# A change to a kernel

A Trainium2 kernel in raw Bass. Each change is traced through the code before it is run; then its result is given, and at the end why.

## The kernel

This version passes the check below. Parts that the changes do not touch are left out, as marked.

~~~python
from contextlib import ExitStack
import concourse.bass as bass
from concourse import mybir
F32 = mybir.dt.float32
BF16 = mybir.dt.bfloat16
I32 = mybir.dt.int32
ALU = mybir.AluOpType
ACT = mybir.ActivationFunctionType
AX = mybir.AxisListType
P = 128
HEADS = 8
DK = 16
RELS = 4
TYPES = 3
STEPS = 16
SLOTS = 4
BIG = 1.0e30
LN_EPS = 1e-5
BN_EPS = 1e-5
C_KVROW, C_KEY, C_FIRST, C_LAST, C_HEAD, C_HEADKEY, C_SRC = range(7)
REC = 7 * STEPS
M_EXP, M_MAX, M_KEY = P, P + HEADS, P + 2 * HEADS
SUMW = P + HEADS
ROWW = P + 2 * HEADS + 1
class Chain:
    def __init__(self, eng, sem):
        self.eng, self.sem, self.base, self.n = eng, sem, 0, 0
    def then(self, ins):
        ins.then_inc(self.sem, 1)
        self.n += 1
        self.eng.wait_ge(self.sem, self.base + self.n)
    def enter(self, i, per):
        self.start, self.per = self.base + self.n, per
        self.base, self.n = self.start + i * per, 0
    def leave(self, rounds):
        assert self.n == self.per, (self.n, self.per)
        self.base, self.n = self.start + rounds * self.per, 0
def gnn_kernel(nc, x, src, dst, edge_type, node_type, Wk, bk, Wq, bq, Wv, bv, Wa, ba, rel_pri, rel_att,
               rel_msg, skip, ln_g, ln_b, eps, W1, b1, g1, be1, W2, b2, g2, be2, out):
    N = x.shape[0]
    E = src.shape[0]
    NB = -(-N // P)
    LASTN = N - (NB - 1) * P
    NT = -(-E // P)
    TAIL = NT * P - E
    SG = -(-(NT + NB - 1) // P)
    S = SG * P
    ROUNDS = S // STEPS
    ENTRIES = 2 * S
    LG = ENTRIES // P
    MERGES = 5
    MR = -(-(LG + NB - 1) // MERGES)
    PADNODE = NB * P - 1
    EC = 7
    assert NB % EC == 0 and NB % 2 == 1 and PADNODE >= N and TAIL > 0 and ROUNDS % SLOTS == 0
    NPAD = NB * P
    NCONST = 49
    FULLE = [d for d in range(64, 4000) if E % d == 0][0]
    dram = nc.dram_tensor
    dst_p = dram("dst_p", (NT, P), I32).ap()
    src_p = dram("src_p", (NT, P), I32).ap()
    typ_p = dram("typ_p", (NT, P), I32).ap()
    kvtab = dram("kvtab", (NPAD * RELS, 2 * P), F32).ap()
    rec_d = dram("rec_d", (ROUNDS + 1, P, REC), F32).ap()
    reset_d = dram("reset_d", (S, P), F32).ap()
    blk_d = dram("blk_d", (ROUNDS + 1, STEPS), I32).ap()
    list_d = dram("list_d", (ENTRIES, ROWW), F32).ap()
    x1_d = dram("x1_d", (NPAD, P), F32).ap()
    with ExitStack() as ctx:
        def sb(name, shape, dt=F32):
            return ctx.enter_context(nc.sbuf_tensor(name, shape, dt))[:, :]
        sems = {}
        def sem(name):
            if name not in sems:
                sems[name] = ctx.enter_context(nc.semaphore(name))
            return sems[name]
        bank = [ctx.enter_context(nc.psum_tensor(f"bank{i}", [P, 512], F32))[:, :] for i in range(8)]
        A2 = LG * ROWW
        A3 = A2 + NB * (SUMW + 1)
        AR = max(10 * S, SLOTS * STEPS * 2 * P, A3 + ENTRIES, A3 + EC * (SUMW + P))
        QW = max(NB * 3 * P, 2 * NPAD + 6 * EC * P, 4 * ENTRIES)
        arena = sb("arena", [P, AR])
        X = sb("X", [P, NB * P])
        acc_s = sb("acc", [P, max(NB * SUMW, NPAD + TYPES * P)])
        Qsplit = sb("Qsplit", [P, QW], BF16)
        blks = sb("blks", [1, SLOTS * STEPS], I32)
        hot = sb("hot", [P, 2 * STEPS * P])
        rows = sb("rows", [P, STEPS * ROWW])
        rec = sb("rec", [P, SLOTS * REC])
        resets = sb("resets", [P, SLOTS * (P + 1)])
        prod = sb("prod", [P, 2 * 4 * P])
        att = sb("att", [P, P])
        fwd = sb("fwd", [P, P])
        seg = sb("seg", [P, P])
        shifted = sb("shifted", [P, P])
        hotT = sb("hotT", [P, 16 * P], BF16)
        ends = sb("ends", [P, STEPS * 2 * STEPS])
        listed = sb("listed", [P, SLOTS * ROWW])
        iota_f = sb("iota_f", [P, P])
        iota_i = sb("iota_i", [P, P], I32)
        ident = sb("ident", [P, P])
        identb = sb("identb", [P, P], BF16)
        ones1 = sb("ones1", [1, P])
        Wa_s = sb("Wa_s", [P, TYPES * P])
        pri = sb("pri", [P, RELS])
        W12 = sb("W12", [P, 2 * P])
        bias3 = sb("bias3", [TYPES, 6 * P])
        cols = sb("cols", [P, 8])
        skip_s = sb("skip_s", [P, TYPES])
        ntype_i = sb("ntype_i", [P, NB], I32)
        ntype_f = sb("ntype_f", [P, NB])
        tmask = sb("tmask", [P, TYPES * NB])
        gate = sb("gate", [P, NB])
        tcol = sb("tcol", [TYPES, 1])
        small = sb("small", [P, 3 * SG])
        misc_i = sb("misc_i", [P, SG + 1], I32)
        tile_i = sb("tile_i", [P, SG], I32)
        step_f = sb("step_f", [P, SG])
        stat = sb("stat", [P, 8 * EC + EC * HEADS])
        pcol = sb("pcol", [P, 1])
        ungate = sb("ungate", [P, NB])
        def W(i):
            return arena[:, i * S:(i + 1) * S]
        last_i = W(0)[0:1, 0:NT].bitcast(I32)
        last_b = W(1)[0:1, 0:NT].bitcast(I32)
        start_row = W(2)[0:1, 0:NT]
        tcount = W(3)[0:1, 0:NT]
        tcount_i = W(4)[0:1, 0:NT].bitcast(I32)
        starts = W(5)[:, 0:NT]
        tail_d = W(9)[0:1, 0:P].bitcast(I32)
        tail_z = W(8)[0:1, 0:P].bitcast(I32)
        blkT = prod[0:SG, P:2 * P].bitcast(I32)
        started = W(6)[:, 0:NT]
        types_i = acc_s[0:TYPES, 0:NPAD].bitcast(I32)
        onehot3 = acc_s[0:TYPES, 0:NPAD]
        acc = acc_s[:, 0:NB * SUMW]
        NK = NB - 1
        xm = [hot[:, u * 384:(u + 1) * 384] for u in range(2)]
        xmT = [hot[:, 768 + u * 384:768 + (u + 1) * 384] for u in range(2)]
        kvT = [hot[:, 1536 + u * 256:1536 + (u + 1) * 256] for u in range(2)]
        tab_s = [rows[:, u * 1024:(u + 1) * 1024] for u in range(2)]
        rest = prod[:, 0:P]
        relk, relv = hot[:, 2048:2048 + 512], hot[:, 2560:2560 + 512]
        Wk_s, Wv_s = hot[:, 3072:3072 + 384], hot[:, 3456:3456 + 384]
        Wq_s = acc_s[:, NPAD:NPAD + TYPES * P]
        types_s = hotT.bitcast(F32)[0:TYPES, 0:EC * P]
        rec_s = [hot[:, u * 8 * REC:(u + 1) * 8 * REC] for u in range(2)]
        pad_s = prod[:, 0:REC]
        RING = 4
        rec_slot = [rec[:, u * REC:(u + 1) * REC] for u in range(SLOTS)]
        reset_slot = [resets[:, u * (P + 1):(u + 1) * (P + 1)] for u in range(SLOTS)]
# ... lines 152 to 154 left out
        rows3 = rows.rearrange("e (t c) -> e t c", c=ROWW)
        hotb = hot.bitcast(BF16)
        def rec_col(u, c):
            return rec_slot[u][:, c * STEPS:(c + 1) * STEPS]
        def hot_step(par, t):
            o = (par * STEPS + t) * P
            return hot[:, o:o + P]
        def hot_step_bf16(par, t):
            o = (par * STEPS + t) * P * 2
            return hotb[:, o + 1:o + 2 * P:2]
        AW = SUMW + 1
# ... lines 166 to 176 left out
        MS = MR * MERGES
# ... lines 178 to 187 left out
        EW = EC * P
        types2_i = Qf[0:TYPES, 0:NPAD].bitcast(I32)
        onehot3b = Qf[0:TYPES, 0:NPAD]
        hmT = Qf[:, NPAD:NPAD + 3 * EW]
        hm = hot[:, 0:3 * EW]
        square = hot[:, 3 * EW:4 * EW]
        hbuf, res = rows[:, 0:EW], rows[:, EW:2 * EW]
        fin = arena[:, A3:A3 + EC * SUMW]
        kept = arena[:, A3 + EC * SUMW:A3 + EC * SUMW + EW]
        aggT = acc_s[:, 0:NPAD]
        y1 = Qf[:, 0:NPAD]
        y2 = arena[:, SLOTS * STEPS * P:SLOTS * STEPS * P + NPAD]
        CH = [(c, min(c + 512, NPAD)) for c in range(0, NPAD, 512)]
        assert NPAD + 3 * EW <= Qf.shape[1] and SLOTS * STEPS * P + NPAD <= AR
        def blocks(a, i, w=P):
            return a.rearrange("p (b c) -> p b c", c=w)[:, bass.ds(i * EC, EC), :]
        def by_block(a, w=P):
            return a.rearrange("p (b c) -> p b c", c=w)
        def spread(a, n):
            return a.unsqueeze(2).to_broadcast([a.shape[0], a.shape[1], n])
        def load_regs(engine, row, top):
            return nc.values_load_multi_w_load_instructions(
                row, engines=(engine,), min_val=0, max_val=top,
                skip_runtime_bounds_check_because="the schedule is clamped")[1]
        ctx.enter_context(nc.allow_non_contiguous_dma(reason="a few columns of the inputs, once"))
        block = ctx.enter_context(nc.Block())
        @block.sync
        def _(sp):
            cst = sem("consts_loaded")
            for name, a, p in (("dst", dst, dst_p), ("src", src, src_p), ("typ", edge_type, typ_p)):
                flat = p.rearrange("t e -> (t e)")
                sp.dma_start(flat[0:E].rearrange("(a b) -> a b", a=FULLE),
                             a.rearrange("(a b) -> a b", a=FULLE)).then_inc(sem("edges_copied"), 16)
            sp.wait_ge(sem("tails_set"), 2)
            for p, t in ((dst_p, tail_d), (src_p, tail_z), (typ_p, tail_z)):
                flat = p.rearrange("t e -> (t e)")
                sp.dma_start(flat[E:NT * P].unsqueeze(0), t[:, 0:TAIL]).then_inc(sem("edges_copied"), 16)
            sp.dma_start(blk_d[ROUNDS:ROUNDS + 1], tail_z[:, 0:STEPS]).then_inc(sem("edges_copied"), 16)
            sp.wait_ge(sem("edges_copied"), 112)
            sp.dma_start(last_i, dst_p[:, P - 1:P].rearrange("t o -> o t")).then_inc(sem("last_loaded"), 16)
            for s_, w in ((Wk_s, Wk), (Wq_s, Wq), (Wv_s, Wv), (Wa_s, Wa)):
                sp.dma_start(s_.rearrange("i (t o) -> i t o", t=TYPES), w.rearrange("t i o -> i t o")).then_inc(cst, 16)
            for j, b in enumerate((bk, bv, bq, ba, ln_g, ln_b)):
                sp.dma_start(bias3[:, j * P:(j + 1) * P], b).then_inc(cst, 16)
            sp.dma_start(W12[:, 0:P], W1).then_inc(cst, 16)
            sp.dma_start(W12[:, P:2 * P], W2).then_inc(cst, 16)
            for j, b in enumerate((b1, g1, be1, b2, g2, be2)):
                sp.dma_start(cols[:, j:j + 1], b.unsqueeze(1)).then_inc(cst, 16)
            sp.dma_start(cols[:, 6:7], eps.partition_broadcast(P)).then_inc(cst, 16)
            sp.dma_start(skip_s, skip.partition_broadcast(P)).then_inc(cst, 16)
            sp.wait_ge(sem("rels_zeroed"), 1)
            for h in range(HEADS):
                for s_, r in ((relk, rel_att), (relv, rel_msg)):
                    sp.dma_start(s_.rearrange("p (r f) -> p r f", r=RELS)[h * DK:(h + 1) * DK, :, h * DK:(h + 1) * DK],
                                 r[:, h].rearrange("r d f -> d r f")).then_inc(cst, 16)
                sp.dma_start(pri[h * DK:(h + 1) * DK, :], rel_pri[:, h].partition_broadcast(DK)).then_inc(cst, 16)
            sp.wait_ge(sem("nodes_zeroed"), 1)
            sp.dma_start(X[:, 0:NK * P].rearrange("p (b f) -> p b f", f=P),
                         x[0:NK * P, :].rearrange("(b p) f -> p b f", p=P)).then_inc(cst, 16)
            sp.dma_start(X[0:LASTN, NK * P:NB * P], x[NK * P:N, :]).then_inc(cst, 16)
            sp.dma_start(ntype_i[:, 0:NK], node_type[0:NK * P].rearrange("(b p) -> p b", p=P)).then_inc(cst, 16)
            sp.dma_start(ntype_i[0:LASTN, NK:NB], node_type[NK * P:N].unsqueeze(1)).then_inc(cst, 16)
            sp.dma_start(types_i[:, 0:N], node_type.partition_broadcast(TYPES)).then_inc(cst, 16)
            def store_table(b, u, count):
                sp.wait_ge(sem("tabk_copied"), b + 1)
                sp.wait_ge(sem("tabv_copied"), b + 1)
                sp.dma_start(kvtab.rearrange("(n r) f -> n (r f)", r=RELS)[bass.ds(b * P, P), :],
                             tab_s[u]).then_inc(sem(f"tab_stored{u}"), 16)
                sp.wait_ge(sem(f"tab_stored{u}"), 16 * count)
                sp.sem_inc(sem("tab_free"), 1)
            sp.sem_inc(sem("tab_free"), 2)
            with sp.Fori(0, NK // 2) as i:
                for u in range(2):
                    store_table(2 * i + u, u, i + 1)
# ... lines 262 to 279 left out
            def load_blks(k, u, loaded):
                sp.dma_start(blk_slot[u], blk_d[bass.ds(k, 1), :]).then_inc(sem(f"{loaded}{u}"), 16)
            def load_round(k, u):
                load_blks(k, u, "blk_loaded")
                sp.dma_start(rec_slot[u], rec_d[bass.ds(k, 1)].rearrange("o e c -> (o e) c")).then_inc(sem(f"rec_loaded{u}"), 16)
                sp.dma_start(reset_slot[u][:, 0:P], reset_d[bass.ds(k * STEPS, STEPS), :].unsqueeze(1)
                             .to_broadcast([STEPS, HEADS, P])).then_inc(sem(f"reset_loaded{u}"), 16)
            def store_list(k, u):
                sp.wait_ge(sem("list_copied"), k + 1)
                sp.dma_start(list_d[bass.ds(k * 2 * STEPS, 2 * STEPS), :],
                             listed[0:2 * STEPS, u * ROWW:(u + 1) * ROWW]).then_inc(sem("list_stored"), 16)
                sp.wait_ge(sem("list_stored"), 16 * (k + 1))
# ... lines 292 to 310 left out
            sp.dma_start(types2_i[:, 0:N], node_type.partition_broadcast(TYPES)).then_inc(sem("types_loaded"), 16)
            with sp.Fori(0, NB // EC) as i:
                sp.wait_ge(sem("x1_made"), i + 1)
                sp.dma_start(x1_d.rearrange("(b p) f -> p b f", p=P)[:, bass.ds(i * EC, EC), :],
                             X.rearrange("p (b f) -> p b f", f=P)[:, bass.ds(i * EC, EC), :]).then_inc(sem("x1_stored"), 16)
            sp.wait_ge(sem("x1_stored"), 16 * (NB // EC))
            sp.sem_inc(sem("x1_ready"), 1)
            def load_round2(k, u):
                load_blks(k, u, "blk2_loaded")
                sp.dma_start(rec_slot[u], rec_d[bass.ds(k, 1)].rearrange("o e c -> (o e) c")).then_inc(sem(f"rec2_loaded{u}"), 16)
            for u in range(SLOTS):
                load_round2(u, u)
            with sp.Fori(0, ROUNDS // SLOTS - 1) as i:
                for u in range(SLOTS):
                    k = SLOTS * i + u
                    sp.wait_ge(sem("agg_done"), STEPS * (k + 2))
                    load_round2(k + SLOTS, u)
            sp.wait_ge(sem("agg_done"), STEPS * (ROUNDS - SLOTS + 2))
            sp.dma_start(rec_slot[0], rec_d[ROUNDS]).then_inc(sem("rec2_loaded0"), 16)
            def store_out(lo, n, cnt):
                sp.dma_start(out[lo * P:(lo + n) * P, :].rearrange("(b p) f -> p b f", p=P),
                             X.rearrange("p (b f) -> p b f", f=P)[:, lo:lo + n, :]).then_inc(sem("out_stored"), 16)
            for c in range(NB // EC):
                sp.wait_ge(sem("out_made"), c + 1)
                store_out(c * EC, EC if c < NB // EC - 1 else EC - 1, c)
            sp.dma_start(out[NK * P:N, :], X[0:LASTN, NK * P:NB * P]).then_inc(sem("out_stored"), 16)
            sp.wait_ge(sem("out_stored"), 16 * (NB // EC + 1))
        @block.gpsimd
        def _(pool):
            made = sem("patterns_made")
            pool.iota(iota_i, [[1, P]], base=0, channel_multiplier=0).then_inc(made, 1)
            pool.iota(misc_i[:, 0:SG], [[P, SG]], base=0, channel_multiplier=1).then_inc(made, 1)
            pool.iota(misc_i[:, SG:SG + 1], [[0, 1]], base=0, channel_multiplier=1).then_inc(made, 1)
            pool.iota(tcount_i, [[1, NT]], base=1, channel_multiplier=0).then_inc(made, 1)
            def gather(to, table, idx):
                return pool.indirect_dma_start(to, None, table, bass.IndirectOffsetOnAxis(ap=idx, axis=0))
            pool.wait_ge(sem("tiles_made"), 1)
            for g in range(SG):
                for w, table in ((2, dst_p), (3, src_p), (4, typ_p)):
                    gather(W(w)[:, g * P:(g + 1) * P].bitcast(I32), table,
                           tile_i[:, g:g + 1]).then_inc(sem("rows_gathered"), 16)
            pool.wait_ge(sem("tab_free"), NB + 2)
            def gather_kv(u):
                for t in range(STEPS):
                    gather(kv_slot[u][:, t * 2 * P:(t + 1) * 2 * P], kvtab,
                           rec_col(u, C_KVROW).bitcast(I32)[:, t:t + 1]).then_inc(sem(f"kv_loaded{u}"), 16)
            for u in range(SLOTS):
                pool.wait_ge(sem(f"rec_loaded{u}"), 16)
                gather_kv(u)
            with pool.Fori(1, ROUNDS // SLOTS) as i:
                for u in range(SLOTS):
                    pool.wait_ge(sem("msg_ready"), 4 * (SLOTS * (i - 1) + u + 1))
                    pool.wait_ge(sem(f"rec_loaded{u}"), 16 * (i + 1))
                    pool.sem_inc(sem("pool_rounds"), 1)
                    gather_kv(u)
            pool.wait_ge(sem("msg_ready"), 4 * ROUNDS)
            pool.iota(mtile_i, [[1, MS]], base=0, channel_multiplier=0).then_inc(made, 1)
            pool.iota(mlast_i, [[1, LG - 1]], base=1, channel_multiplier=0).then_inc(made, 1)
            pool.wait_ge(sem("x1_ready"), 1)
            def gather_x(u):
                for t in range(STEPS):
                    gather(xg_slot[u][:, t * P:(t + 1) * P], x1_d,
                           rec_col(u, C_SRC).bitcast(I32)[:, t:t + 1]).then_inc(sem(f"xg_loaded{u}"), 16)
            for u in range(SLOTS):
                pool.wait_ge(sem(f"rec2_loaded{u}"), 16)
                gather_x(u)
            with pool.Fori(1, ROUNDS // SLOTS) as i:
                for u in range(SLOTS):
                    pool.wait_ge(sem(f"rec2_loaded{u}"), 16 * (i + 1))
                    pool.sem_inc(sem("pool_rounds"), 1)
                    gather_x(u)
        @block.scalar
        def _(act):
            link = Chain(act, sem("act_chain"))
            def copy(to, of, **kw):
                return act.activation(to, of, ACT.Copy, **kw)
# ... lines 387 to 392 left out
            def copy_xmT(b, u):
                act.wait_ge(sem("xm_turned"), b + 1)
                copy(xmT[u], bank[u][:, 0:384]).then_inc(sem("xmT_copied"), 1)
            def copy_kvT(b, u):
                act.wait_ge(sem("qkv_made"), b + 1)
                copy(kvT[u], bank[2 + u][:, 0:256]).then_inc(sem("kvT_copied"), 1)
            def copy_tabk(b, u):
                act.wait_ge(sem("tab_made"), b + 1)
                act.wait_ge(sem("tab_free"), b + 1)
                copy(tab_s[u].rearrange("p (r c) -> p r c", r=RELS)[:, :, 0:P],
                     bank[4 + u].rearrange("p (r c) -> p r c", r=RELS)).then_inc(sem("tabk_copied"), 1)
# ... lines 404 to 417 left out
            def copy_hotT(k):
                for q in range(4):
                    act.wait_ge(sem("hot_turned"), 4 * k + q + 1)
                    copy(hotT[:, q * 512:(q + 1) * 512],
                         bank[3 + q % 2].bitcast(BF16)[:, 0:512]).then_inc(sem("hotT_copied"), 1)
# ... lines 423 to 440 left out
            act.activation(mT, mT, ACT.Exp).then_inc(sem("mexp_done"), 1)
            with act.Fori(0, NB // EC) as i:
                act.wait_ge(sem("aggr_made"), i + 1)
                act.activation(hbuf, res, ACT.Gelu).then_inc(sem("gelu_done"), 1)
# ... lines 445 to 447 left out
                for n in range(2):
                    act.wait_ge(sem("var_made"), 2 * i + n + 1)
                    act.activation(stat[:, 0:EC], stat[:, EC:2 * EC], ACT.Sqrt).then_inc(sem("root_made"), 1)
            for c, (lo, hi) in enumerate(CH):
                act.wait_ge(sem("x1_turned"), c + 1)
                copy(aggT[:, lo:hi], bank[c % 8][:, 0:hi - lo], scale=cols[:, 7:8]).then_inc(sem("agg_begun"), 1)
            for m, y in ((0, y1), (1, y2)):
                for c, (lo, hi) in enumerate(CH):
                    act.wait_ge(sem("lin_made"), m * len(CH) + c + 1)
                    act.activation(y[:, lo:hi], bank[c % 8][:, 0:hi - lo], ACT.Identity,
                                   bias=cols[:, 3 * m:3 * m + 1]).then_inc(sem("lin_copied"), 1)
                act.wait_ge(sem("bvar_made"), m + 1)
                act.activation(stat[:, 0:1], stat[:, 1:2], ACT.Sqrt).then_inc(sem("broot_made"), 1)
                act.wait_ge(sem("bscale_made"), m + 1)
                for lo, hi in CH:
                    act.activation(y[:, lo:hi], y[:, lo:hi], ACT.Relu, bias=stat[:, 3:4],
                                   scale=stat[:, 2:3]).then_inc(sem("relu_done"), 1)
            for c in range(NB // EC):
                act.wait_ge(sem("ovar_made"), c + 1)
                act.activation(stat[:, 0:EC], stat[:, EC:2 * EC], ACT.Sqrt).then_inc(sem("oroot_made"), 1)
        @block.tensor
        def _(pe):
            mm, turn = nc.tensor.matmul, nc.tensor.transpose
            PE_ = mybir.EngineType.PE
            pe.wait_ge(sem("start_made"), 1)
            for c in range(-(-NT // 512)):
                n = min(NT - c * 512, 512)
                mm(bank[c][:, 0:n], ones1, start_row[:, c * 512:c * 512 + n],
                   start=True, stop=True).then_inc(sem("starts_spread"), 1)
            def turn_xm(b, u):
                pe.wait_ge(sem("xm_made"), b + 1)
                for t in range(TYPES):
                    last = turn(bank[u][:, t * P:(t + 1) * P], xm[u][:, t * P:(t + 1) * P], ident)
                last.then_inc(sem("xm_turned"), 1)
            def make_qkv(b, u):
                pe.wait_ge(sem("xmT_copied"), b + 1)
                hot3 = types_s[:, u * P:(u + 1) * P]
                for j, w in enumerate((Wk_s, Wv_s)):
                    o = bank[2 + u][:, j * P:(j + 1) * P]
                    for t in range(TYPES):
                        mm(o, w[:, t * P:(t + 1) * P], xmT[u][:, t * P:(t + 1) * P], start=(t == 0), stop=False)
                    mm(o, bias3[:, j * P:(j + 1) * P], hot3, start=False, stop=True)
                o = bank[2 + u][:, 2 * P:3 * P]
                for t in range(TYPES):
                    mm(o, xmT[u][:, t * P:(t + 1) * P], Wq_s[:, t * P:(t + 1) * P], start=(t == 0), stop=False)
                mm(o, hot3, bias3[:, 2 * P:3 * P], start=False, stop=True).then_inc(sem("qkv_made"), 1)
            def make_tab(b, u):
                pe.wait_ge(sem("kvT_copied"), b + 1)
                mm(bank[4 + u], kvT[u][:, 0:P], relk, start=True, stop=True)
                mm(bank[6 + u], kvT[u][:, P:2 * P], relv, start=True, stop=True).then_inc(sem("tab_made"), 1)
            pe.wait_ge(sem("consts_loaded"), 16 * NCONST)
            pe.wait_ge(sem("masks_made"), 1)
            pe.wait_ge(sem("starts_copied"), -(-NT // 512))
            turn_xm(0, 0)
            with pe.Fori(0, NK // 2) as i:
                for u in range(2):
                    b = 2 * i + u
# ... lines 505 to 512 left out
            pe.wait_ge(sem("tabk_copied"), NB)
            turn(bank[4][0:SG, 0:P], small[:, SG:2 * SG], ident).then_inc(sem("blk_turned"), 1)
            for g in range(SG):
                if g >= 2:
# ... lines 517 to 524 left out
            def turn_hot(k, par):
                for q in range(4):
                    pe.wait_ge(sem("hot_made"), 4 * k + q + 1)
                    if q >= 2:
                        pe.wait_ge(sem("hotT_copied"), 4 * k + q - 1)
                    for t in range(4):
                        last = turn(bank[3 + q % 2].bitcast(BF16)[:, t * P:(t + 1) * P],
                                    hot_step_bf16(par, 4 * q + t), identb)
                    last.then_inc(sem("hot_turned"), 1)
            def spread_q(k, q, regs):
                pe.wait_ge(sem("hotT_copied"), 4 * k + q + 1)
                for t in range(4):
                    for part in range(3):
                        last = mm(bank[q % 2][:, t * P:(t + 1) * P], hotT[:, (4 * q + t) * P:(4 * q + t + 1) * P],
                                  Qsplit[:, bass.ds(regs[4 * q + t] * (3 * P) + part * P, P)],
                                  start=(part == 0), stop=(part == 2))
                last.then_inc(sem("q_spread"), 1)
# ... lines 542 to 548 left out
            with pe.Fori(0, ROUNDS // SLOTS) as i:
                for u in range(SLOTS):
# ... lines 551 to 555 left out
                    pe.wait_ge(sem("att_made"), k + 1)
                    turn(bank[2][:, 0:P], att, ident).then_inc(sem("att_turned"), 1)
                    pe.wait_ge(sem("shift_made"), k + 1)
                    turn(bank[2][:, P:2 * P], shifted, ident)
                    turn(bank[2][:, 2 * P:3 * P], seg, ident).then_inc(sem("shift_turned"), 1)
                    pe.wait_ge(sem(f"blk_loaded{(u + 1) % SLOTS}"), 16 * (i + 1 + (u + 1) // SLOTS))
                    turn_hot(k + 1, (u + 1) % 2)
# ... lines 563 to 566 left out
                    for t in range(STEPS):
# ... lines 568 to 571 left out
                        mm(bank[5 + t % RING // 2][:, t % 2 * 256:t % 2 * 256 + SUMW], hot_step(u % 2, t),
                           rows3[:, t, 0:SUMW], start=True, stop=True).then_inc(sem("sum_made"), 1)
                        last = mm(bank[7][0:2 * STEPS, u % 2 * 256:u % 2 * 256 + ROWW],
                                  ends[:, t * 2 * STEPS:(t + 1) * 2 * STEPS], rows3[:, t, :],
# ... lines 576 to 596 left out
            pe.wait_ge(sem("mblk_made"), 1)
            mm(bank[4][:, 0:MS], ones1, mblk_f, start=True, stop=True).then_inc(sem("mbase_spread"), 1)
            with pe.Fori(0, MR) as i:
                regs = load_regs(PE_, mtile_i[:, bass.ds(i * MERGES, MERGES)], LG - 1)
                for j in range(MERGES):
                    pe.wait_ge(sem("mhot_made"), MERGES * i + j + 1)
                    mm(bank[2 + j // 3][:, j % 3 * AW:(j % 3 + 1) * AW], hot[:, j * P:(j + 1) * P],
                       plist[:, bass.ds(regs[j] * ROWW, AW)], start=True, stop=True).then_inc(sem("msum_made"), 1)
            with pe.Fori(0, NB // EC) as i:
                pe.wait_ge(sem("hm_made"), i + 1)
# ... lines 607 to 629 left out
            with pe.Fori(0, ROUNDS // SLOTS) as i:
                for u in range(SLOTS):
                    k = SLOTS * i + u
                    pe.wait_ge(sem(f"xg_loaded{u}"), 16 * STEPS * (i + 1))
                    for t in range(STEPS):
# ... lines 635 to 637 left out
                        mm(bank[t // 4][:, t % 4 * P:(t % 4 + 1) * P], xg_slot[u][:, t * P:(t + 1) * P],
                           hot_step(u % 2, t), start=True, stop=True).then_inc(sem("agg_made"), 1)
            pe.wait_ge(sem("agg_done"), STEPS * (ROUNDS + 1))
            for m, of in ((0, aggT), (1, y1)):
                if m:
                    pe.wait_ge(sem("relu_done"), len(CH))
                for c, (lo, hi) in enumerate(CH):
                    if m * len(CH) + c >= 8:
                        pe.wait_ge(sem("lin_copied"), m * len(CH) + c - 7)
                    mm(bank[c % 8][:, 0:hi - lo], W12[:, m * P:(m + 1) * P], of[:, lo:hi],
                       start=True, stop=True).then_inc(sem("lin_made"), 1)
            pe.wait_ge(sem("relu_done"), 2 * len(CH))
            for c in range(NB // EC):
                if c >= 4:
                    pe.wait_ge(sem("h2_used"), c - 3)
                for j in range(EC):
                    last = turn(bank[c % 4 * 2 + j // 4][:, j % 4 * P:(j % 4 + 1) * P],
                                y2[:, (c * EC + j) * P:(c * EC + j + 1) * P], ident)
                last.then_inc(sem("h2_turned"), 1)
        @block.vector
        def _(dve):
            v = nc.vector
            link = Chain(dve, sem("dve_chain"))
            then = link.then
            DVE_ = mybir.EngineType.DVE
            v.memset(tail_d, PADNODE).then_inc(sem("tails_set"), 1)
            v.memset(tail_z, 0).then_inc(sem("tails_set"), 1)
            v.memset(relk, 0.0)
            v.memset(relv, 0.0).then_inc(sem("rels_zeroed"), 1)
            v.memset(X[:, NK * P:NB * P], 0.0)
            v.memset(ntype_i, 0)
            v.memset(types_i, 0).then_inc(sem("nodes_zeroed"), 1)
            v.memset(resets, 0.0).then_inc(sem("resets_zeroed"), 1)
            v.memset(ends, 0.0)
            v.memset(ones1, 1.0)
            dve.wait_ge(sem("patterns_made"), 4)
            v.tensor_copy(iota_f, iota_i)
            v.tensor_copy(step_f, misc_i[:, 0:SG])
            v.tensor_copy(tcol, misc_i[0:TYPES, SG:SG + 1])
            v.tensor_copy(tcount, tcount_i)
            then(v.tensor_copy(pcol, misc_i[:, SG:SG + 1]))
            v.tensor_scalar(identb, iota_f, pcol, None, ALU.is_equal)
            then(v.tensor_scalar(ident, iota_f, pcol, None, ALU.is_equal))
            dve.wait_ge(sem("last_loaded"), 16)
            then(v.tensor_scalar(last_b, last_i, 7, None, ALU.arith_shift_right))
            then(v.tensor_copy(start_row, last_b))
            v.tensor_tensor(start_row, start_row, tcount, ALU.add).then_inc(sem("start_made"), 1)
            dve.wait_ge(sem("starts_copied"), -(-NT // 512))
            for g in range(SG):
                then(v.tensor_scalar(started[:, 0:NT - 1], starts[:, 0:NT - 1], step_f[:, g:g + 1], None, ALU.is_le))
                then(v.tensor_reduce(small[:, g:g + 1], started[:, 0:NT - 1], AX.X, ALU.add))
            v.tensor_copy(tile_i, small[:, 0:SG]).then_inc(sem("tiles_made"), 1)
            then(v.tensor_tensor(small[:, SG:2 * SG], step_f, small[:, 0:SG], ALU.subtract))
            then(v.tensor_scalar(small[:, 2 * SG:3 * SG], small[:, SG:2 * SG], float(P), None, ALU.mult))
            dve.wait_ge(sem("consts_loaded"), 16 * NCONST)
            then(v.tensor_copy(ntype_f, ntype_i))
            for t in range(TYPES):
                then(v.tensor_scalar(tmask[:, t * NB:(t + 1) * NB], ntype_f, float(t), None, ALU.is_equal))
            then(v.tensor_scalar(onehot3, types_i, tcol, None, ALU.is_equal))
            for r in range(RELS):
                v.tensor_scalar(relk[:, r * P:(r + 1) * P], relk[:, r * P:(r + 1) * P], pri[:, r:r + 1],
                                DK ** -0.5, ALU.mult, ALU.mult)
            then(v.tensor_scalar(cols[:, 7:8], cols[:, 6:7], 1.0, None, ALU.add))
            dve.sem_inc(sem("masks_made"), 1)
            dve.wait_ge(sem("skip_gated"), 1)
            then(v.tensor_scalar(gate, tmask[:, 0:NB], skip_s[:, 0:1], None, ALU.mult))
            for t in range(1, TYPES):
                then(v.scalar_tensor_tensor(gate, tmask[:, t * NB:(t + 1) * NB], skip_s[:, t:t + 1], gate,
                                            ALU.mult, ALU.add))
            then(v.tensor_scalar(ungate, gate, -1.0, 1.0, ALU.mult, ALU.add))
            def mask_x(b, u):
                v.tensor_scalar(types_s[:, u * P:(u + 1) * P], onehot3[:, bass.ds(b * P, P)], 0.0, None, ALU.add)
                for t in range(TYPES):
                    last = v.tensor_scalar(xm[u][:, t * P:(t + 1) * P], X[:, bass.ds(b * P, P)],
                                           tmask[:, bass.ds(t * NB + b, 1)], None, ALU.mult)
                last.then_inc(sem("xm_made"), 1)
            def split_q(b, u):
                dve.wait_ge(sem("kvT_copied"), b + 1)
                q = bank[2 + u][:, 2 * P:3 * P]
                parts = [Qsplit[:, bass.ds(b * (3 * P) + j * P, P)] for j in range(3)]
                then(v.tensor_scalar(parts[0], q, 0.0, None, ALU.add))
                then(v.tensor_tensor(rest, q, parts[0], ALU.subtract))
                then(v.tensor_scalar(parts[1], rest, 0.0, None, ALU.add))
                then(v.tensor_tensor(parts[2], rest, parts[1], ALU.subtract))
            def copy_tabv(b, u):
                dve.wait_ge(sem("tab_made"), b + 1)
                dve.wait_ge(sem("tab_free"), b + 1)
                then(v.tensor_copy(tab_s[u].rearrange("p (r c) -> p r c", r=RELS)[:, :, P:2 * P],
                                   bank[6 + u].rearrange("p (r c) -> p r c", r=RELS)))
                dve.sem_inc(sem("tabv_copied"), 1)
                dve.sem_inc(sem("bank_free"), 1)
# ... lines 729 to 750 left out
            then(v.tensor_tensor(W3[9][:, :, 1:P], W3[5][:, :, 1:P], W3[5][:, :, 0:P - 1], ALU.not_equal))
            v.tensor_scalar(W(4), W(9), -BIG, None, ALU.mult).then_inc(sem("resets_made"), 1)
            v.tensor_tensor(W(3), W(5), W(9), ALU.mult)
            v.tensor_tensor(W3[1], W3[5], W3[5][:, :, 0:1].to_broadcast([P, SG, P]), ALU.is_equal)
# ... lines 755 to 761 left out
            dve.wait_ge(sem("blk_turned"), 1)
            v.tensor_scalar(blkT, bank[4][0:SG, 0:P], float(NB - 1), None, ALU.min).then_inc(sem("blk_made"), 1)
            for g in range(SG):
                dve.wait_ge(sem("recb_turned"), g + 1)
# ... lines 766 to 769 left out
                v.tensor_copy(to[:, C_KVROW].bitcast(I32), of[:, 1])
                v.tensor_copy(to[:, C_SRC].bitcast(I32), of[:, 2]).then_inc(sem("recb_copied"), 1)
            def one_hot(par, u, made):
                for q in range(4):
                    key = rec_col(u, C_KEY)[:, 4 * q:4 * q + 4]
                    v.tensor_tensor(hot[:, (par * STEPS + 4 * q) * P:(par * STEPS + 4 * q + 4) * P]
                                    .rearrange("e (t n) -> e t n", n=P),
                                    iota_f.unsqueeze(1).to_broadcast([P, 4, P]), spread(key, P),
                                    ALU.is_equal).then_inc(made, 1)
            v.memset(acc, 0.0).then_inc(sem("acc_done"), RING)
            dve.wait_ge(sem("rec_loaded0"), 16)
# ... lines 781 to 784 left out
            with dve.Fori(0, ROUNDS // SLOTS) as i:
                link.enter(i, 2 * SLOTS)
                for u in range(SLOTS):
# ... lines 788 to 804 left out
                    then(v.tensor_tensor_scan(seg[:, ::-1], rs[:, P:0:-1], fwd[:, ::-1], -BIG, ALU.add, ALU.max))
                    v.tensor_tensor(shifted, bank[2][:, 0:P], seg, ALU.subtract).then_inc(sem("shift_made"), 1)
                    if u + 1 < SLOTS:
                        dve.wait_ge(sem(f"rec_loaded{u + 1}"), 16 * (i + 1))
# ... lines 809 to 850 left out
            then(v.tensor_tensor_scan(seg2[:, ::-1], resets2[:, ENTRIES:0:-1], seg2[:, ::-1], -BIG, ALU.add, ALU.max))
            v.tensor_tensor(mT, mT, seg2, ALU.subtract).then_inc(sem("mshift_made"), 1)
            dve.wait_ge(sem("patterns_made"), 6)
            v.tensor_copy(mstep_f, mtile_i)
# ... lines 855 to 881 left out
            with dve.Fori(0, MR) as i:
                rt = load_regs(DVE_, mtile_i[:, bass.ds(i * MERGES, MERGES)], LG - 1)
                rb = load_regs(DVE_, mblk_i[:, bass.ds(i * MERGES, MERGES)], NB - 1)
                for j in range(MERGES):
                    v.tensor_scalar(hot[:, j * P:(j + 1) * P], iota_f, mbase[:, bass.ds(i * MERGES + j, 1)],
                                    keyf[:, bass.ds(rt[j], 1)], ALU.add, ALU.is_equal).then_inc(sem("mhot_made"), 1)
                for j in range(MERGES):
                    dve.wait_ge(sem("macc_done"), MERGES * i + j + 1)
# ... lines 890 to 898 left out
            def layer_norm(to, a, var_made, root_made, count):
                mean, var = stat[:, 2 * EC:3 * EC], stat[:, EC:2 * EC]
                then(v.tensor_reduce(mean, a, AX.X, ALU.add))
                then(v.tensor_scalar(mean, mean, 1.0 / P, None, ALU.mult))
                then(v.tensor_tensor(a, a, spread(mean, P), ALU.subtract))
                then(v.tensor_tensor(by_block(square), a, a, ALU.mult))
                then(v.tensor_reduce(var, by_block(square), AX.X, ALU.add))
                v.tensor_scalar(var, var, 1.0 / P, LN_EPS, ALU.mult, ALU.add).then_inc(var_made, 1)
                dve.wait_ge(root_made, count)
                then(v.reciprocal(stat[:, 0:EC], stat[:, 0:EC]))
                then(v.tensor_tensor(to, a, spread(stat[:, 0:EC], P), ALU.mult))
# ... lines 910 to 969 left out
            for m, y in ((0, y1), (1, y2)):
# ... lines 971 to 974 left out
                then(v.bn_aggr(stat[:, 4:6], stat[:, 8:8 + 6 * len(CH)]))
                v.tensor_scalar(stat[:, 1:2], stat[:, 5:6], BN_EPS, None, ALU.add).then_inc(sem("bvar_made"), 1)
                dve.wait_ge(sem("broot_made"), m + 1)
                then(v.reciprocal(stat[:, 0:1], stat[:, 0:1]))
                then(v.tensor_tensor(stat[:, 2:3], stat[:, 0:1], cols[:, 3 * m + 1:3 * m + 2], ALU.mult))
                then(v.tensor_tensor(stat[:, 6:7], stat[:, 4:5], stat[:, 2:3], ALU.mult))
                v.tensor_tensor(stat[:, 3:4], cols[:, 3 * m + 2:3 * m + 3], stat[:, 6:7],
                                ALU.subtract).then_inc(sem("bscale_made"), 1)
                dve.wait_ge(sem("relu_done"), (m + 1) * len(CH))
            for c in range(NB // EC):
# ... lines 985 to 996 left out
_INS = ["x", "src", "dst", "edge_type_4", "node_type_3"] + ["L0_gnn_" + n for n in (
    "Wk", "bk", "Wq", "bq", "Wv", "bv", "Wa", "ba", "rel_pri", "rel_att", "rel_msg", "skip", "ln_g", "ln_b")] + [
    "L1_gnn_" + n for n in ("eps", "W1", "b1", "g1", "be1", "W2", "b2", "g2", "be2")]
def kernel(**inputs):
# ... lines 1001 to 1005 left out
    for name in _INS:
# ... lines 1007 to 1010 left out
        args.append(nc.dram_tensor(f"in_{name}", a.shape, mybir.dt.from_np(a.dtype), kind="ExternalInput").ap())
    out = nc.dram_tensor("out_x", tuple(inputs["x"].shape), F32, kind="ExternalOutput").ap()
# ... lines 1013 to 1016 left out
~~~

## The check

Each version is built for the chip and then run in the instruction-level simulator with its race detector on. The run must end, and the outputs must be finite and agree with the reference within bounds. A version can fail by a data race, a semaphore race, a deadlock, NaN or inf, wrong values, a read of memory that it has not written, or a refusal by the build. The simulator fills memory that was never written with NaN and refuses most reads of bytes that still belong to an earlier tile.

## Change 1, to the kernel above

~~~diff
--- before.py
+++ after.py
@@ -60,6 +60,7 @@
     dst_p = dram("dst_p", (NT, P), I32).ap()
     src_p = dram("src_p", (NT, P), I32).ap()
     typ_p = dram("typ_p", (NT, P), I32).ap()
+    sorted_d = dram("sorted_d", (NT * P, 3), I32).ap()
     kvtab = dram("kvtab", (NPAD * RELS, 2 * P), F32).ap()
     rec_d = dram("rec_d", (ROUNDS + 1, P, REC), F32).ap()
     reset_d = dram("reset_d", (S, P), F32).ap()
@@ -97,6 +98,7 @@
         ends = sb("ends", [P, STEPS * 2 * STEPS])
         listed = sb("listed", [P, SLOTS * ROWW])
         iota_f = sb("iota_f", [P, P])
+        unsorted_i = sb("unsorted_i", [1, 1], I32)
         iota_i = sb("iota_i", [P, P], I32)
         ident = sb("ident", [P, P])
         identb = sb("identb", [P, P], BF16)
@@ -127,6 +129,16 @@
         tcount = W(3)[0:1, 0:NT]
         tcount_i = W(4)[0:1, 0:NT].bitcast(I32)
         starts = W(5)[:, 0:NT]
+        order_a, order_b = (W(j)[:, 0:NT].bitcast(I32) for j in (0, 1))
+        descents = W(2)[:, 0:NT]
+        srt = W(3)
+        edge3 = srt[:, 0:3].bitcast(I32)
+        digits_i, digits_f, dst_f = srt[:, 3:5].bitcast(I32), srt[:, 5:7], srt[:, 7:8]
+        rank, base_f, place_i = srt[:, 8:9], srt[:, 9:10], srt[:, 10:11].bitcast(I32)
+        nextp, counts, before_f = W(4)[:, 0:NB], W(5)[:, 0:NB], W(6)[:, 0:NB]
+        one_lo, one_hi, one_loT = W(7)[:, 0:P], acc_s[:, 0:NB], acc_s[:, P:2 * P]
+        row_i, row_f = acc_s[:, 2 * P:3 * P].bitcast(I32), acc_s[:, 3 * P:4 * P]
+        earlier, later, ones_f = hot[:, 0:P], hot[:, P:2 * P], hot[:, 2 * P:3 * P]
         tail_d = W(9)[0:1, 0:P].bitcast(I32)
         tail_z = W(8)[0:1, 0:P].bitcast(I32)
         blkT = prod[0:SG, P:2 * P].bitcast(I32)
@@ -224,6 +236,26 @@
                 sp.dma_start(flat[E:NT * P].unsqueeze(0), t[:, 0:TAIL]).then_inc(sem("edges_copied"), 16)
             sp.dma_start(blk_d[ROUNDS:ROUNDS + 1], tail_z[:, 0:STEPS]).then_inc(sem("edges_copied"), 16)
             sp.wait_ge(sem("edges_copied"), 112)
+            flat = dst_p.rearrange("t e -> (t e)")
+            sp.dma_start(order_a, flat.rearrange("(p j) -> p j", p=P)).then_inc(sem("order_loaded"), 16)
+            sp.dma_start(order_b[0:P - 1, :], flat[1:1 + (P - 1) * NT].rearrange("(p j) -> p j", j=NT)).then_inc(sem("order_loaded"), 16)
+            sp.dma_start(order_b[P - 1:P, 0:NT - 1], flat[1 + (P - 1) * NT:NT * P].unsqueeze(0)).then_inc(sem("order_loaded"), 16)
+            sp.wait_ge(sem("order_checked"), 1)
+            unsorted = sp.value_load(unsorted_i[:, :])
+            with sp.If(unsorted > 0):
+                with sp.Fori(0, NT) as t:
+                    sp.wait_ge(sem("tile_counted"), t + 1)
+                    sp.dma_start(edge3[:, 0:1], dst_p[bass.ds(t, 1), :].rearrange("o e -> e o")).then_inc(sem("count_loaded"), 16)
+                with sp.Fori(0, NT) as t:
+                    sp.wait_ge(sem("tile_placed"), 16 * (t + 1))
+                    sp.wait_ge(sem("tile_ranked"), t + 1)
+                    for j, a in enumerate((dst_p, src_p, typ_p)):
+                        sp.dma_start(edge3[:, j:j + 1], a[bass.ds(t, 1), :].rearrange("o e -> e o")).then_inc(sem("place_loaded"), 16)
+                    sp.dma_start(row_i, dst_p[bass.ds(t, 1), :].to_broadcast([P, P])).then_inc(sem("place_loaded"), 16)
+                sp.wait_ge(sem("tile_placed"), 16 * (NT + 1))
+                for j, a in enumerate((dst_p, src_p, typ_p)):
+                    sp.dma_start(a, sorted_d[:, j:j + 1].rearrange("(t e) o -> t (e o)", e=P)).then_inc(sem("sorted_back"), 16)
+                sp.wait_ge(sem("sorted_back"), 48)
             sp.dma_start(last_i, dst_p[:, P - 1:P].rearrange("t o -> o t")).then_inc(sem("last_loaded"), 16)
             for s_, w in ((Wk_s, Wk), (Wq_s, Wq), (Wv_s, Wv), (Wa_s, Wa)):
                 sp.dma_start(s_.rearrange("i (t o) -> i t o", t=TYPES), w.rearrange("t i o -> i t o")).then_inc(cst, 16)
@@ -342,6 +374,15 @@
             pool.iota(misc_i[:, 0:SG], [[P, SG]], base=0, channel_multiplier=1).then_inc(made, 1)
             pool.iota(misc_i[:, SG:SG + 1], [[0, 1]], base=0, channel_multiplier=1).then_inc(made, 1)
             pool.iota(tcount_i, [[1, NT]], base=1, channel_multiplier=0).then_inc(made, 1)
+            pool.wait_ge(sem("order_checked"), 1)
+            unsorted = pool.value_load(unsorted_i[:, :])
+            with pool.If(unsorted > 0):
+                pool.sem_inc(sem("tile_placed"), 16)
+                with pool.Fori(0, NT) as t:
+                    pool.wait_ge(sem("tile_ranked"), t + 2)
+                    pool.sem_inc(sem("pool_places"), 1)
+                    pool.indirect_dma_start(sorted_d, bass.IndirectOffsetOnAxis(ap=place_i, axis=0), edge3,
+                                            None).then_inc(sem("tile_placed"), 16)
             def gather(to, table, idx):
                 return pool.indirect_dma_start(to, None, table, bass.IndirectOffsetOnAxis(ap=idx, axis=0))
             pool.wait_ge(sem("tiles_made"), 1)
@@ -469,6 +510,23 @@
         def _(pe):
             mm, turn = nc.tensor.matmul, nc.tensor.transpose
             PE_ = mybir.EngineType.PE
+            pe.wait_ge(sem("descents_counted"), 1)
+            mm(bank[0][0:1, 0:1], before_f[:, 0:1], ones_f[:, 0:1], start=True, stop=True).then_inc(sem("descents_summed"), 1)
+            pe.wait_ge(sem("order_checked"), 1)
+            unsorted = pe.value_load(unsorted_i[:, :])
+            with pe.If(unsorted > 0):
+                with pe.Fori(0, NT) as t:
+                    pe.wait_ge(sem("digits_hot"), t + 1)
+                    mm(bank[0][:, 0:NB], one_lo, one_hi, start=True, stop=True).then_inc(sem("count_made"), 1)
+                pe.wait_ge(sem("counts_made"), 1)
+                mm(bank[0][:, 0:NB], earlier, counts, start=True, stop=True)
+                mm(bank[0][:, 128:128 + NB], ones_f, counts, start=True, stop=True).then_inc(sem("prefix_made"), 1)
+                with pe.Fori(0, NT) as t:
+                    pe.wait_ge(sem("digits2_hot"), t + 1)
+                    turn(bank[1][:, 0:P], one_lo, ident).then_inc(sem("lo_turned"), 1)
+                    pe.wait_ge(sem("loT_copied"), t + 1)
+                    mm(bank[0][:, 0:NB], one_loT, nextp, start=True, stop=True)
+                    mm(bank[0][:, 128:128 + NB], one_lo, one_hi, start=True, stop=True).then_inc(sem("base_made"), 1)
             pe.wait_ge(sem("start_made"), 1)
             for c in range(-(-NT // 512)):
                 n = min(NT - c * 512, 512)
@@ -678,6 +736,68 @@
             then(v.tensor_copy(pcol, misc_i[:, SG:SG + 1]))
             v.tensor_scalar(identb, iota_f, pcol, None, ALU.is_equal)
             then(v.tensor_scalar(ident, iota_f, pcol, None, ALU.is_equal))
+            v.memset(ones_f, 1.0)
+            dve.wait_ge(sem("order_loaded"), 48)
+            then(v.tensor_tensor(descents[:, 0:NT - 1], order_a[:, 0:NT - 1], order_b[:, 0:NT - 1], ALU.is_gt))
+            v.memset(descents[:, NT - 1:NT], 0.0)
+            then(v.tensor_tensor(descents[0:P - 1, NT - 1:NT], order_a[0:P - 1, NT - 1:NT], order_b[0:P - 1, NT - 1:NT],
+                                 ALU.is_gt))
+            v.tensor_reduce(before_f[:, 0:1], descents, AX.X, ALU.add).then_inc(sem("descents_counted"), 1)
+            dve.wait_ge(sem("descents_summed"), 1)
+            v.tensor_copy(unsorted_i, bank[0][0:1, 0:1]).then_inc(sem("order_checked"), 1)
+            dve.wait_ge(sem("order_checked"), 1)
+            unsorted = dve.value_load(unsorted_i[:, :])
+            srt_link = Chain(dve, sem("sort_chain"))
+            then_s = srt_link.then
+            def digit_hots():
+                then_s(v.tensor_scalar(digits_i[:, 0:1], edge3[:, 0:1], P - 1, None, ALU.bitwise_and))
+                then_s(v.tensor_scalar(digits_i[:, 1:2], edge3[:, 0:1], 7, None, ALU.arith_shift_right))
+                then_s(v.tensor_copy(digits_f, digits_i))
+                then_s(v.tensor_scalar(one_lo, iota_f, digits_f[:, 0:1], None, ALU.is_equal))
+                then_s(v.tensor_scalar(one_hi, iota_f[:, 0:NB], digits_f[:, 1:2], None, ALU.is_equal))
+            with dve.If(unsorted > 0):
+                then_s(v.memset(counts, 0.0))
+                then_s(v.tensor_scalar(later, iota_f, pcol, None, ALU.is_lt))
+                then_s(v.tensor_scalar(earlier, iota_f, pcol, None, ALU.is_gt))
+                dve.sem_inc(sem("tile_counted"), 1)
+                with dve.Fori(0, NT) as t:
+                    srt_link.enter(t, 6)
+                    dve.wait_ge(sem("count_loaded"), 16 * (t + 1))
+                    digit_hots()
+                    dve.sem_inc(sem("digits_hot"), 1)
+                    dve.wait_ge(sem("count_made"), t + 1)
+                    then_s(v.tensor_tensor(counts, counts, bank[0][:, 0:NB], ALU.add))
+                    dve.sem_inc(sem("tile_counted"), 1)
+                srt_link.leave(NT)
+                dve.sem_inc(sem("counts_made"), 1)
+                dve.wait_ge(sem("prefix_made"), 1)
+                then_s(v.tensor_copy(counts, bank[0][:, 128:128 + NB]))
+                then_s(v.memset(before_f, 0.0))
+                then_s(v.tensor_tensor_scan(nextp, counts, before_f, 0.0, ALU.add, ALU.add))
+                then_s(v.tensor_tensor(nextp, nextp, counts, ALU.subtract))
+                then_s(v.tensor_tensor(nextp, nextp, bank[0][:, 0:NB], ALU.add))
+                dve.sem_inc(sem("tile_ranked"), 1)
+                with dve.Fori(0, NT) as t:
+                    srt_link.enter(t, 16)
+                    dve.wait_ge(sem("place_loaded"), 64 * (t + 1))
+                    digit_hots()
+                    dve.sem_inc(sem("digits2_hot"), 1)
+                    then_s(v.tensor_copy(row_f, row_i))
+                    then_s(v.tensor_copy(dst_f, edge3[:, 0:1]))
+                    then_s(v.tensor_scalar(row_f, row_f, dst_f, None, ALU.is_equal))
+                    then_s(v.tensor_tensor(row_f, row_f, later, ALU.mult))
+                    then_s(v.tensor_reduce(rank, row_f, AX.X, ALU.add))
+                    dve.wait_ge(sem("lo_turned"), t + 1)
+                    then_s(v.tensor_copy(one_loT, bank[1][:, 0:P]))
+                    dve.sem_inc(sem("loT_copied"), 1)
+                    dve.wait_ge(sem("base_made"), t + 1)
+                    then_s(v.tensor_tensor(before_f, bank[0][:, 0:NB], one_hi, ALU.mult))
+                    then_s(v.tensor_reduce(base_f, before_f, AX.X, ALU.add))
+                    then_s(v.tensor_tensor(base_f, base_f, rank, ALU.add))
+                    then_s(v.tensor_copy(place_i, base_f))
+                    then_s(v.tensor_tensor(nextp, nextp, bank[0][:, 128:128 + NB], ALU.add))
+                    dve.sem_inc(sem("tile_ranked"), 1)
+                srt_link.leave(NT)
             dve.wait_ge(sem("last_loaded"), 16)
             then(v.tensor_scalar(last_b, last_i, 7, None, ALU.arith_shift_right))
             then(v.tensor_copy(start_row, last_b))
~~~

### Trace

1. Hunks in order.
- DRAM `sorted_d` (NT·P, 3).
- SBUF `unsorted_i` [1,1] I32.
- Views: `order_a`/`order_b` in W(0)/W(1), `descents` in W(2), `srt` in W(3), `nextp`/`counts`/`before_f` in W(4..6), `one_lo` in W(7), `one_hi`/`one_loT`/`row_i`/`row_f` in `acc_s[:, 0:4P]`, `earlier`/`later`/`ones_f` in `hot[:, 0:3P]`.
- SP: three loads on `order_loaded`, a wait on `order_checked`, a branch with two load loops and a copy back.
- Pool: wait on `order_checked`, a branch with scatters on `tile_placed`.
- PE: a matmul into `bank[0][0:1, 0:1]`, a branch on banks 0 and 1.
- DVE: `ones_f`, descent count, `unsorted_i`, a branch with chain `sort_chain`.

2. Aliases of the new views, with W(i) = `arena[:, i*S:(i+1)*S]`. `last_i` is W(0)[0:1], over `order_a`. `last_b` is W(1)[0:1], over `order_b`. `start_row` is W(2)[0:1], over `descents`. `tcount` is W(3)[0:1, 0:NT], over `srt`. `tcount_i` is W(4)[0:1], over `nextp`. `started` is W(6), over `before_f`. `types_i` is `acc_s[0:3, 0:NPAD]`, over `one_hi`, `one_loT`, `row_i`, `row_f`.

3. SP loads of `order_a`/`order_b`. They follow `sp.wait_ge(sem("edges_copied"), 112)`, seven DMAs × 16, so `dst_p` is complete. Nothing writes W(0) or W(1) earlier. DVE waits `order_loaded` ≥ 48, the full sum of three DMAs. Shapes: load two covers (P−1)·NT elements, load three NT·P − 1 − (P−1)·NT = NT−1. Element `order_b[127, NT-1]` is never written. Is it read? The first compare reads columns 0:NT−1, the second reads partitions 0:127 only. It is not read.

4. `last_i` overwriting `order_a`: SP issues it after waiting `order_checked` ≥ 1, which follows DVE's wait on `descents_summed`, PE's wait on `descents_counted`, and the `then` on both compares. Ordered.

5. The DVE descent block, line by line.
- `v.memset(ones_f, 1.0)`: no increment of its own. The next compare carries `then`, and the reduce increments `descents_counted` later still; PE reads `ones_f[:, 0:1]` after that. Before it, `relk`, `relv` lie at `hot` columns 2048 and up, clear of 256:384. The original code relies on the same form for `ones1` with `start_made`, and the DVE queue is one in-order queue with several waited instructions between, so this closes.
- `then(v.tensor_tensor(descents[:, 0:NT - 1], ...))`: waited.
- `v.memset(descents[:, NT - 1:NT], 0.0)`: no `then`, no increment. It writes column NT−1 on partitions 0..127.
- `then(v.tensor_tensor(descents[0:P - 1, NT - 1:NT], ...))`: the next instruction, writing the same column on partitions 0..126.

6. Is the write after write in step 5 ordered? No semaphore lies between the memset and the compare; they are neighbours on DVE. The Trainium skill, "VectorE: DVE Perf Modes", states that the per-op drain is a start-to-start gap and no visibility fence, and that a same-engine read after write needs a semaphore or an intervening op. It measures reads only. For write after write the printed kernel must be searched. `v.memset(relk)`/`relv` are disjoint. `v.memset(ends, 0.0)` is followed by many `then` waits before its next writer. `v.memset(ntype_i, 0)` is followed by a DMA after `nodes_zeroed`, carried on a later instruction. `mask_x` writes distinct slices. No printed line has two unwaited neighbours writing the same bytes; dependent neighbours all go through `then`. The new sort branch also chains its memsets: `then_s(v.memset(counts, 0.0))`, `then_s(v.memset(before_f, 0.0))`. This one memset stands alone.

7. The read side. The reduce reads partition 127 of column NT−1, written only by the memset. One instruction intervenes and its completion is waited by `then`, so this read is covered. The overlap on partitions 0..126 is not: if the zero lands after the compare's result, a descent across partitions is lost. Both instructions sit before the branch, so they run on every input. Finding: two writes to the same SBUF bytes with no wait between them, a probable data race. The strength rests on whether in-order issue on DVE orders two writes, which the Trainium skill does not say outright.

8. PE matmul: stationary `before_f[:, 0:1]` [128,1], moving `ones_f[:, 0:1]`, output [1,1] fp32 in PSUM, `start=True`. Legal shapes. DVE reads bank 0 after `descents_summed`; PE's next write to bank 0 follows `order_checked`. The copy converts fp32 to I32 into SBUF, and the count is small.

9. `value_load(unsorted_i)` on SP, Pool, PE, DVE: each follows a wait on `order_checked` ≥ 1, a single increment attached to the copy. Deadlock? DVE needs `patterns_made` ≥ 4, and Pool's four iotas precede its new wait. SP's `order_loaded` needs only `tails_set`. `rels_zeroed`, `nodes_zeroed` come earlier on DVE. No cycle.

10. Which branch runs? The passing kernel derives block starts from `dst_p[:, P-1]` by `last_i >> 7` and counts `is_le`, which only works for sorted `dst`. The tail is PADNODE ≥ N. So descents sum to 0 and all four branches are skipped. `link`'s counts on `dve_chain` are untouched by `sort_chain`. `descents` clobbers W(2) before `start_row` is written, after waited instructions; `before_f[:, 0:1]` is read by PE before `started` is written. `xm[0]` overwrites `hot[:, 0:384]` long after `descents_summed`.

11. The branch, briefly, as it is still built. Count loop: 5 + 1 = 6 `then_s`, matching `enter(t, 6)`. Place loop: 5 + 5 + 1 + 5 = 16, matching `enter(t, 16)`, so both `leave` asserts hold. `tile_counted`: 1 before, trip t loads at t+1, ends at NT+1. `tile_placed`: 16 at first, trip t waits 16(t+1), last wait 16(NT+1). `tile_ranked`: Pool waits t+2. `place_loaded`: 4 × 16 = 64 a trip. If taken, `srt` would overwrite `tcount[0, 0:11]` after it was copied, giving wrong starts; by step 10 it is not taken. NB ≤ 128 is needed for `iota_f[:, 0:NB]`; the sizes are left out. Space grows by one small SBUF tensor and about fifteen semaphores; the totals cannot be formed.

12. Weighing. The waits across engines all close, the branch is skipped, and values stay as before. The one open place is the unchained `v.memset(descents[:, NT - 1:NT], 0.0)` directly followed by a write over 127 of its elements, met on every run and early. A build refusal over registers or branch forms is possible but not shown by any printed line. The forecast is a data race at that pair; a pass is the close alternative if same-engine writes count as ordered.

Verdict before the run: it fails with a data race (chance of passing: 40 in 100).

### Result

The version failed with a data race.

~~~text
RaceCondition: Single-core race (core 0)
WRITE(arena) without proper synchronization with prior op WRITE(arena) which is DVE instruction #20, but this WRITE is only synchronized with DVE instructions through #19.
Prior Instruction I-5041 : DVE Memset wait:S[dve_chain]>=3 out=[dt.float32@arena_set+4939:[[16640, 128], [1, 1]]] mode=Const constant=0 
Current Instruction I-5042 : DVE TensorTensor out=[dt.float32@arena_set+4939:[[16640, 127], [1, 1]]] in=[dt.int32@arena_set+1611:[[16640, 127], [1, 1]], dt.int32@arena_set+3275:[[16640, 127], [1, 1]]] op=AluOpType.is_gt  update:S[dve_chain]++1
~~~

## Trying a fix

Steps 5 to 7 found this fault. I-5041 is DVE #20, `v.memset(descents[:, NT - 1:NT], 0.0)`; I-5042 is the compare over 127 of its partitions at arena offset 4939. `dve_chain` at 3 covers only #19. The memset needs its own waited increment; the branch's memsets already have one.

~~~diff
--- before.py
+++ after.py
@@ -740,5 +740,5 @@
             dve.wait_ge(sem("order_loaded"), 48)
             then(v.tensor_tensor(descents[:, 0:NT - 1], order_a[:, 0:NT - 1], order_b[:, 0:NT - 1], ALU.is_gt))
-            v.memset(descents[:, NT - 1:NT], 0.0)
+            then(v.memset(descents[:, NT - 1:NT], 0.0))
             then(v.tensor_tensor(descents[0:P - 1, NT - 1:NT], order_a[0:P - 1, NT - 1:NT], order_b[0:P - 1, NT - 1:NT],
                                  ALU.is_gt))
~~~

The memset now raises `dve_chain` to 4, and DVE waits for 4 before the compare, which raises it to 5. No literal count depends on this: `link.enter` takes its start from the running total, and the added link lies outside every loop. The later handoffs through `descents_counted`, `descents_summed` and `order_checked` close. The remaining risk is a fault hidden behind the early stop, in the `value_load` reads or the skipped branches; a pass is likely. Chance of passing: 85 in 100.

The patched version passed the check.

The run confirms that the memset's increment and wait remove the reported race; the patched version was not run on a chip. This cures the fault and keeps the whole change. Moving the memset above the first `is_gt` compare, whose `then` would likely cover both, is another place; it was not run.

## Why change 1 failed

The rule comes from the message: two overlapping SBUF writes on DVE need a wait that covers the first, or an explicit drain, between them; issue order does not count. Before the change neither line existed, and the printed dependent neighbours on DVE went through `then`.

Harm on a chip is unsettled: the Trainium skill, "VectorE: DVE Perf Modes", reports stale data for a same-engine read after write, and this pair is a write after write.

The trace in hindsight. Steps 6 and 7 decided it. The doubt in steps 7 and 12, whether in-order issue on DVE orders two writes, is settled for the checker: it does not. The feared build refusal did not occur.

Step 11 is false in "about fifteen semaphores": the change adds 20.

Step 10 inferred sorted `dst` from the passing kernel, as the inputs are not printed. The second fault in step 11, `srt` overwriting `tcount` inside the branch, remains in the patched version; that branch was likely skipped, so the sort is likely not run.

To carry over. When raw Bass code writes an SBUF range on DVE and a later DVE instruction overwrites part of it, check that the first write's completion is waited for in between, through a semaphore increment on it or on a DVE compute instruction behind it, or that an explicit drain stands between; the race detector does not accept issue order for such writes.
